# A change to a kernel

A Trainium2 kernel in raw Bass. Each change is traced through the code before it is run; then its result is given, and at the end why.

## The inputs

From the reference program:

~~~python
kernel_name = 'mk_seq_preln_d4_jaxref_r8_d91d40'
~~~

The reference program's inputs, by name, type and shape:

~~~text
L0_attn_x: float32 [4, 512, 128]
L0_attn_w_qkv: float32 [384, 128]
L0_attn_w_o: float32 [128, 128]
L0_ffn_q_node_w: float32 [15, 128]
L0_ffn_q_node_b: float32 [15]
L0_ffn_q_w1: float32 [16, 128, 64]
L0_ffn_q_b1: float32 [16, 64]
L0_ffn_q_w2: float32 [16, 64, 128]
L0_ffn_q_b2: float32 [16, 128]
L0_ffn_k_node_w: float32 [15, 128]
L0_ffn_k_node_b: float32 [15]
L0_ffn_k_w1: float32 [16, 128, 64]
L0_ffn_k_b1: float32 [16, 64]
L0_ffn_k_w2: float32 [16, 64, 128]
L0_ffn_k_b2: float32 [16, 128]
L0_ffn_v_node_w: float32 [15, 128]
L0_ffn_v_node_b: float32 [15]
L0_ffn_v_w1: float32 [16, 128, 64]
L0_ffn_v_b1: float32 [16, 64]
L0_ffn_v_w2: float32 [16, 64, 128]
L0_ffn_v_b2: float32 [16, 128]
L1_attn_Wq: float32 [128, 128]
L1_attn_Wk: float32 [128, 128]
L1_attn_Wv: float32 [128, 128]
L1_attn_Wout: float32 [128, 128]
L1_attn_bout: float32 [128]
L1_ffn_router_w: float32 [128, 16]
L1_ffn_router_b: float32 [16]
L1_ffn_w_gate: float32 [16, 128, 176]
L1_ffn_w_up: float32 [16, 128, 176]
L1_ffn_w_down: float32 [16, 176, 128]
L1_ffn_sw_gate: float32 [128, 176]
L1_ffn_sw_up: float32 [128, 176]
L1_ffn_sw_down: float32 [176, 128]
L2_attn_in_proj_w: float32 [256, 128]
L2_attn_conv_w: float32 [128, 1, 4]
L2_attn_conv_b: float32 [128]
L2_attn_x_proj_w: float32 [33, 128]
L2_attn_dt_proj_w: float32 [128, 1]
L2_attn_dt_proj_b: float32 [128]
L2_attn_A_log: float32 [128, 16]
L2_attn_out_proj_w: float32 [128, 128]
L2_ffn_Wg: float32 [128, 8]
L2_ffn_W1: float32 [8, 128, 256]
L2_ffn_W2: float32 [8, 128, 256]
L2_ffn_W3: float32 [8, 256, 128]
L3_attn_W_in: float32 [128, 128]
L3_attn_b_in: float32 [128]
L3_attn_W_gx: float32 [128, 128]
L3_attn_b_gx: float32 [128]
L3_attn_W_ga: float32 [128, 128]
L3_attn_b_ga: float32 [128]
L3_attn_a_param: float32 [128]
L3_attn_W_out: float32 [128, 128]
L3_attn_b_out: float32 [128]
L3_ffn_weight: float32 [8, 128, 128]
L3_ffn_bias: float32 [8, 128]
L3_ffn_router_weight: float32 [8, 128]
L3_ffn_router_bias: float32 [8]
~~~

## The kernel

This version passes the check below. Parts that the changes do not touch are left out, as marked.

~~~python
from contextlib import ExitStack
import numpy as np
import concourse.bass as bass
from concourse import mybir
F32 = mybir.dt.float32
BF16 = mybir.dt.bfloat16
U32 = mybir.dt.uint32
ALU = mybir.AluOpType
ACT = mybir.ActivationFunctionType
AX = mybir.AxisListType
P = 128
D = 128
NB, S = 4, 512
TT = S // P
NT = NB * TT
NTOK = NB * S
EPS = 1e-5
DEPTH, LEAF_W = 4, 64
LEAVES, NODES = 2 ** DEPTH, 2 ** DEPTH - 1
HCH = LEAVES * LEAF_W // P
OFF_PATH = 2.0 ** 60
SCALE0 = float(np.float32(1.0) / np.sqrt(D).astype(np.float32))
HEADS, DH = 16, 8
SCALE1 = float(DH ** (-0.25))
GROUPS = HEADS // 4
PARTS = 3
MROW = PARTS * PARTS * DH
KSTACK = 96
E1, F1, K1 = 16, 176, 2
F1R = F1 - P
CAP = int(np.ceil(1.25 * NTOK * K1 / E1))
NPAIR = E1 // 2
PT = 2 * CAP // P
SKIP = float(1 << 20)
NSTATE, DCONV = 16, 4
E2, H2 = 8, 256
E3 = 8
TREES = ("q", "k", "v")
# ... lines 39 to 67 left out
    before = np.triu(np.ones((P, P), np.float32), 1)
# ... lines 69 to 74 left out
def build(nc, a, out, upto=99):
    with ExitStack() as ctx:
        held = {}
        ctx.enter_context(nc.allow_non_contiguous_dma(reason="a bias goes one element to a partition"))
        def sb(name, shape, dt=F32):
            return ctx.enter_context(nc.sbuf_tensor("sb_" + name, shape, dt))
        def sem(name):
            if name not in held:
                held[name] = ctx.enter_context(nc.semaphore(name))
            return held[name]
        psum = ctx.enter_context(nc.psum_tensor("psum", [P, 8, S], F32))
# ... lines 86 to 88 left out
        sumrow, before, iota = sb("sumrow", [P, 4]), sb("before", [P, P], BF16), sb("iota", [P, 16])
# ... lines 90 to 99 left out
        WIDE = sb("wide", [P, 6 * LEAVES * LEAF_W])
# ... lines 101 to 122 left out
        dt_w, dt_b = sb("dt_w", [P, 1]), sb("dt_b", [P, 1])
        a_neg = sb("a_neg", [P, NSTATE])
        dt_rep = sb("dt_rep", [P, P])
        wg2 = sb("wg2", [P, E2])
        W_IN, W_GX, W_GA, W_OUT = range(4)
# ... lines 128 to 142 left out
        SCR = 15360
        scr = sb("scr", [P, SCR])
        def view(at, n, dt=F32):
            return scr[:, at:at + n] if dt is F32 else scr[:, at:at + n].bitcast(dt)
# ... lines 147 to 151 left out
        lt = view(10756, S)
        part_r, part_b = view(12288, S)[0:2 * NSTATE], view(12800, S // 2, BF16)[0:2 * NSTATE]
        hidden = view(0, HCH * S).rearrange("p (c s) -> p c s", c=HCH)
        qT0, kT0, v0 = view(4096, S), view(4608, S), view(5120, S)
# ... lines 156 to 175 left out
        def by_expert(at):
            return view(at, NT * E1).rearrange("p (t e) -> p t e", t=NT)
        def by_choice(n, dt=F32):
            return view(5632 + n * K1 * NT, K1 * NT, dt).rearrange("p (k t) -> p k t", k=K1)
# ... lines 180 to 196 left out
        def batches(at):
            return view(at, NB * S).rearrange("p (b s) -> p b s", b=NB)
        def ring(at, n):
            return view(at, n * S).rearrange("p (r s) -> p r s", r=n)
# ... lines 201 to 203 left out
        RB, RC = 4, 4
# ... lines 205 to 209 left out
        q_bounce = nc.dram_tensor("q_bounce", [HEADS, PARTS, DH, S], BF16, kind="Internal").ap()
        k_bounce = nc.dram_tensor("k_bounce", [HEADS, PARTS, DH, S], BF16, kind="Internal").ap()
        expert_in = nc.dram_tensor("expert_in", [E1 * CAP, D], F32, kind="Internal").ap()
        expert_out = nc.dram_tensor("expert_out", [E1 * CAP, D], F32, kind="Internal").ap()
        x_ready, ln_done = sem("x_ready"), sem("ln_done")
        GTILES = 4 * TT
        STACKS, BOUNCES = 16 * PARTS * (1 + PARTS), 16 * 2 * PARTS
        stacked, max_stacked = ([sem(f"{n}{g}") for g in range(GROUPS)] for n in ("stacked", "max_stacked"))
        PAIR_LOADS = 16 * 5
# ... lines 219 to 221 left out
        def x_before(stage):
            return NB * (stage + 1)
        def outs_before(stage):
            return NB * (FFN0, FFN1, ATTN2, ATTN3).index(stage)
        setup = sem("setup")
        SETUP = ("eye_b", "hid1", "logits1", "chosen1", "places1", "dt_rep", "a_neg", "xpad", "logits2", "apar", "apar_8", "apar_16", "logits3", "wparts")
        def turn(k, b):
            return b + NB * (k - 1)
        def run_tiles(engine, steps):
            per = 2 * PT
            def turn_of(u, begin):
                for c in range(per):
                    for k, step in enumerate(steps):
                        if step is None:
                            continue
                        if c >= k:
                            step(u, c - k, per * u + c - k, begin)
                        elif not begin:
                            step(u - 1, per + c - k, per * (u - 1) + per + c - k, False)
            turn_of(0, True)
# ... lines 242 to 265 left out
            def column(name):
                return a[name].rearrange("(n o) -> n o", o=1)
            def load(group, dst, src):
                sp.dma_start(dst, src).then_inc(sem(group), 16)
# ... lines 270 to 309 left out
            def bounce(b):
                sp.wait_ge(sem("kparts_ready"), b + 1)
                for i in range(PARTS):
                    sp.dma_start(q_bounce[:, i], qparts[:, i, :]).then_inc(sem("bounced"), 16)
                    sp.dma_start(k_bounce[:, i], kparts[:, i, :]).then_inc(sem("bounced"), 16)
                sp.wait_ge(sem("bounced"), (b + 1) * BOUNCES)
            def stack(b, g):
                hs = slice(4 * g, 4 * g + 4)
                for j in range(PARTS):
                    rows_j = slice(PARTS * DH * j, PARTS * DH * (j + 1))
                    sp.dma_start(qstack[rows_j, hs, :], q_bounce[hs].rearrange("h i d s -> (i d) h s")).then_inc(stacked[g], 16)
                    for i in range(PARTS):
                        r = DH * (PARTS * j + i)
                        sp.dma_start(kstack[r:r + DH, hs, :], k_bounce[hs, j].rearrange("h d s -> d h s")).then_inc(stacked[g], 16)
            def stack_maxima(b, g):
                n = GROUPS * b + g
                sp.wait_ge(sem("max_rows_ready"), n + 1)
                for i in range(PARTS):
                    sp.dma_start(qstack[96 + i:97 + i, 4 * g:4 * g + 4, :],
                                 max_rows[4 * i:4 * i + 4, g % 2, :]).then_inc(max_stacked[g], 16)
            def stack_batch(b, first, last):
                for g in range(GROUPS):
                    n = GROUPS * b + g
                    if g == 0 or not last:
                        if g >= 1 or not first:
                            sp.wait_ge(sem("scoresT1"), n * GTILES)
                        stack(b, 3) if g == 0 else stack(b + 1, g - 1)
                    if g < GROUPS - 1 or not last:
                        stack_maxima(*((b, g + 1) if g < GROUPS - 1 else (b + 1, 0)))
                    if g == 0 and not last:
                        bounce(b + 1)
# ... lines 341 to 358 left out
            def load_experts(q):
                es, r = slice(2 * q, 2 * q + 2), q % 2
                for at, n in ((0, "gate"), (F1, "up")):
                    sp.dma_start(gate_up[:, r, :, at:at + F1], a[f"L1_ffn_w_{n}"][es].rearrange("e d f -> d e f")).then_inc(x_loaded[r], 16)
                for k, (lo, hi) in enumerate(((0, P), (P, F1))):
                    sp.dma_start(down_[0:hi - lo, r, :, k, :],
                                 a["L1_ffn_w_down"][es].rearrange("e f d -> f e d")[lo:hi]).then_inc(x_loaded[r], 16)
# ... lines 366 to 380 left out
        def _(pool):
# ... lines 382 to 407 left out
            with pool.Fori(0, NB) as b:
                for n in range(NSTATE):
                    if n == 0:
                        pool.wait_ge(sem("dtx_taken"), b + 1)
                    pool.wait_ge(sem("b_spread"), b * NSTATE + n + 1)
                    if n >= RB:
                        pool.wait_ge(sem("scanned"), b * NSTATE + n - RB + 1)
                    nc.gpsimd.tensor_tensor(drive[:, n % RB, :], dtx_now[:], bcast_b[:, n % RB, :], ALU.mult).then_inc(sem("drive_ready"), 1)
        @block.tensor
        def _(pe):
            def bank(n, m=S):
                return psum[:, n, 0:m]
            def mm(out_, w, r, start=True, stop=True, **kw):
                return nc.tensor.matmul(out_, w, r, start=start, stop=stop, **kw)
            def layer_norm(s):
                n = NB * s
                def subtract_mean(b):
                    pe.wait_ge(x_ready, n + b + 1)
                    if b >= 2:
                        pe.wait_ge(sem("ln_squared"), n + b - 1)
                    mm(bank(b % 2), center[:], x[:, b, :]).then_inc(sem("ln_centered"), 1)
                def variance(b):
                    pe.wait_ge(sem("ln_squared"), n + b + 1)
                    if b >= 2:
                        pe.wait_ge(sem("ln_std"), n + b - 1)
                    for t in range(TT):
                        m = mm(psum[:, 2 + b % 2, t:t + 1], squares[:, b % 2, t * P:(t + 1) * P], mean[:, 0:1],
                               skip_group_check=True)
                    m.then_inc(sem("ln_var"), 1)
                def spread_rstd(b):
                    pe.wait_ge(sem("ln_diag"), n + b + 1)
                    if b >= 2:
                        pe.wait_ge(ln_done, n + b - 1)
                    mm(bank(4 + b % 2), ones[:], diag[:, b % 2, :]).then_inc(sem("ln_spread"), 1)
# ... lines 442 to 452 left out
            def stage_norm(s):
                layer_norm(s)
                pe.wait_ge(ln_done, NB * s + NB)
# ... lines 456 to 515 left out
                        def attend(t):
                            pe.wait_ge(sem("probs0"), b * TT + t + 1)
                            if t >= 2:
                                pe.wait_ge(sem("probsT0"), b * TT + t - 1)
                            for k in range(TT):
                                m = nc.tensor.transpose(psum[:, (2, 6)[t % 2], k * P:(k + 1) * P], probs0[:, t % 2, k * P:(k + 1) * P], eye[:])
                            m.then_inc(sem("probs_turned0"), 1)
# ... lines 523 to 530 left out
            def project_q(b):
                mm(bank(6), wT[:, WQ1, :], h[:, b, :]).then_inc(sem("qkv1_done"), 1)
            def project_k(b):
                pe.wait_ge(sem("qparts_ready"), b + 1)
                mm(bank(6), wT[:, WK1, :], h[:, b, :]).then_inc(sem("qkv1_done"), 1)
            def project_v(b):
                pe.wait_ge(sem("kparts_ready"), b + 1)
                mm(bank(6), wT[:, WV1, :], h[:, b, :]).then_inc(sem("qkv1_done"), 1)
            def turn_v(b):
                pe.wait_ge(sem("vT_ready"), b + 1)
                for t in range(TT):
                    m = nc.tensor.transpose(psum[:, 6, t * P:(t + 1) * P], vT1[:, t * P:(t + 1) * P], eye[:])
                m.then_inc(sem("v_turned"), 1)
            def score_for_max(b, g, i, first):
                j, t = divmod(i, TT)
                n = GROUPS * b + g
                if i == 0:
                    pe.wait_ge(stacked[g], (b + 1) * STACKS)
                if i >= 2 or not first:
                    pe.wait_ge(sem("maxed"), n * GTILES + i - 1)
                mm(bank(i % 2), qstack[0:96, 4 * g + j, t * P:(t + 1) * P], kstack[0:96, 4 * g + j, :]).then_inc(sem("scores1"), 1)
            def turn_maxima(b, g):
                n = GROUPS * b + g
                pe.wait_ge(sem("maxparts_ready"), n + 1)
                for t in range(TT):
                    m = mm(psum[0:4 * PARTS, 6, t * P:(t + 1) * P], maxparts[:, g % 2, t].rearrange("p i j -> p (i j)"), eye_b[:],
                           skip_group_check=True)
                m.then_inc(sem("max_turned"), 1)
            def score(b, g, i, first):
                kt, j = divmod(i, 4)
                n = GROUPS * b + g
                if i == 0:
                    pe.wait_ge(max_stacked[g], (b + 1) * 16 * PARTS)
                if i >= 2 or not first:
                    pe.wait_ge(sem("exp1"), n * GTILES + i - 1)
                mm(bank(2 + i % 2), kstack[:, 4 * g + j, kt * P:(kt + 1) * P], qstack[:, 4 * g + j, :]).then_inc(sem("scoresT1"), 1)
            def values(b, g, kt, first):
                n = GROUPS * b + g
                pe.wait_ge(sem("exp1"), n * GTILES + 4 * kt + 4)
                if kt == 0:
                    pe.wait_ge(sem("v_ready"), n + 1)
                    if not first:
                        pe.wait_ge(sem("head_raw_ready"), n)
                for j in range(4):
                    m = mm(psum[32 * j:32 * j + 32, 4, :], v32[:, kt, 4 * g + j, :], expT[:, kt % 2, j, :],
                           kt == 0, kt == TT - 1, tile_position=(0, 32 * j))
                m.then_inc(sem("keys_added"), 1)
            def sum_by_token(b, g):
                n = GROUPS * b + g
                pe.wait_ge(sem("head_raw_ready"), n + 1)
                if not (isinstance(b, int) and n == 0):
                    pe.wait_ge(sem("head_out_ready"), n)
                for t in range(TT):
                    m = mm(psum[:, 5, 4 * t:4 * t + 4], head_raw[:, t * P:(t + 1) * P], sumrow[:], skip_group_check=True)
                m.then_inc(sem("sums_by_token"), 1)
            def spread_inverse(b, g):
                n = GROUPS * b + g
                pe.wait_ge(sem("inv_rows_ready"), n + 1)
                for t in range(TT):
                    m = mm(psum[:, 5, t * P:(t + 1) * P], inv_rows[:, t].rearrange("p j c -> p (j c)"), eye[:], skip_group_check=True)
                m.then_inc(sem("inverse_spread"), 1)
            def project(b, g):
                n = GROUPS * b + g
                pe.wait_ge(sem("head_out_ready"), n + 1)
                if g == 0:
                    pe.wait_ge(x_ready, b + x_before(ATTN1))
                mm(bank(7), woT[:, g, :], head_out, g == 0, g == GROUPS - 1).then_inc(sem("attn_out1"), 1)
            def attend_batch(b, first, last):
                for g in range(GROUPS):
# ... lines 600 to 602 left out
                    for kt in range(TT):
                        for j in range(4):
# ... lines 605 to 608 left out
                            if j == 1 and kt >= 1:
                                values(b, g, kt - 1, begin)
                            elif j == 1 and not begin:
                                values(*prev, TT - 1, False)
                        if kt == 0 and (g < GROUPS - 1 or not last):
# ... lines 614 to 659 left out
            def turn_logits(k, b, n):
                pe.wait_ge(sem("route_logits"), turn(k, b) + 1)
                for t in range(TT):
                    m = nc.tensor.transpose(psum[:, 1, t * P:(t + 1) * P], lt[:, t * P:(t + 1) * P], eye[:])
                m.then_inc(sem("route_logits_turned"), 1)
            def turn_weights(k, b, n):
                pe.wait_ge(sem("route_weights"), turn(k, b) + 1)
                for t in range(TT):
                    m = nc.tensor.transpose(psum[0:n, 3, t * P:(t + 1) * P], weight[:, t, 0:n], eye[:])
                m.then_inc(sem("route_weights_turned"), 1)
# ... lines 670 to 702 left out
                    m = mm(psum[:, 0, (t + 1) * E1:NT * E1].rearrange("p (t e) -> p t e", t=later), ones_b[:],
                           chosen1[:, t, :].unsqueeze(1).broadcast_to([P, later, E1]), False, t == NT - 2, skip_group_check=True)
                m.then_inc(sem("counted1"), 1)
                for b in range(1, NB):
                    shared(b)
                def tile(c):
                    p, j = divmod(c, PT)
                    if j == PT // 2:
                        return ((slice(0, P // 2), p, 0), (slice(P // 2, P), p, 1))
                    return ((slice(0, P), p, j // (PT // 2 + 1)),)
                def turn_in(u, c, n, begin):
                    r = c // PT
                    if c % PT == 0:
                        pe.wait_ge(x_loaded[r], PAIR_LOADS * (u + 1))
                    if c >= 2 or not begin:
                        pe.wait_ge(sem("xT1_ready"), n - 1)
                    nc.tensor.transpose(psum[:, c % 2, 0:P], x_in[:, r, c % PT, :], eye[:]).then_inc(sem("x1_turned"), 1)
                def gate_and_up(u, c, n, begin):
                    pe.wait_ge(sem("xT1_ready"), n + 1)
                    if c >= 2 or not begin:
                        pe.wait_ge(sem("hid1_ready"), n - 1)
                    for rows_, p, e in tile(c):
                        m = mm(psum[rows_, 2 + c % 2, 0:2 * F1], xT_in[:, c % 2, rows_], gate_up[:, p, e, :],
                               tile_position=(0, rows_.start))
                    m.then_inc(sem("up1_done"), 1)
                def turn_hidden(u, c, n, begin):
                    pe.wait_ge(sem("hid1_ready"), n + 1)
                    if c >= 2 or not begin:
                        pe.wait_ge(sem("hidT1_ready"), n - 1)
                    for k in range(2):
                        m = nc.tensor.transpose(psum[:, 4 + c % 2, k * P:(k + 1) * P], hid_rows[:, c % 2, k * P:(k + 1) * P], eye[:])
                    m.then_inc(sem("hid1_turned"), 1)
                def down(u, c, n, begin):
                    pe.wait_ge(sem("hidT1_ready"), n + 1)
                    if c >= 2 or not begin:
                        pe.wait_ge(sem("y1_ready"), n - 1)
                    for rows_, p, e in tile(c):
                        for k in range(2):
                            m = mm(psum[rows_, 6 + c % 2, 0:D], hidT[:, c % 2, k, rows_], down_[:, p, e, k, :], k == 0, k == 1,
                                   tile_position=(0, rows_.start))
                    m.then_inc(sem("y1_done"), 1)
                pe.wait_ge(sem("shared_added"), NB)
                run_tiles(pe, (turn_in, gate_and_up, turn_hidden, down))
                for b in range(NB):
                    pe.wait_ge(sem("combined"), b + 1)
                    if b >= 2:
                        pe.wait_ge(x_ready, x_before(FFN1) + b - 1)
                    for t in range(TT):
                        m = nc.tensor.transpose(psum[:, 6 + b % 2, t * P:(t + 1) * P], gathered[:, b * TT + t, 0, :], eye[:])
                    m.then_inc(sem("batch_out"), 1)
            if upto >= ATTN2:
                stage_norm(ATTN2)
                pe.wait_ge(sem("ffn1_loaded"), 16 * N_FFN1)
                pe.wait_ge(setup, SETUP.index("xpad") + 1)
                def convolve(b):
                    pe.wait_ge(sem("xin_ready"), b + 1)
                    if b >= 2:
                        pe.wait_ge(sem("xconv_ready"), b - 1)
                    for k in range(DCONV):
                        m = mm(bank(4 + b % 2), conv_diag[:, k, :], xpad[:, b, k:k + S], k == 0, k == DCONV - 1)
                    m.then_inc(sem("conv_ready"), 1)
                def state_inputs(b):
                    pe.wait_ge(sem("xconv_ready"), b + 1)
                    if b >= 1:
                        pe.wait_ge(sem("bc_parts"), b)
                    mm(bank(6), wT[:, WSSM, :], xconv[:, b, :])
                    mm(bank(7), dt_rep[:], xconv[:, b, :]).then_inc(sem("ssm_done"), 1)
                for b in range(NB):
                    if b >= 2:
                        pe.wait_ge(sem("xin_ready"), b - 1)
                        pe.wait_ge(sem("zgate_ready"), b - 1)
                    mm(bank(b % 2), wT[:, WX2, :], h[:, b, :])
                    mm(bank(2 + b % 2), wT[:, WZ2, :], h[:, b, :]).then_inc(sem("proj2_done"), 1)
                    if b >= 1:
                        convolve(b - 1)
                    if b >= 2:
                        state_inputs(b - 2)
                convolve(NB - 1)
                state_inputs(NB - 2)
                state_inputs(NB - 1)
                pe.wait_ge(sem("dtx_ready"), NB)
                def add_state(b, n):
                    pe.wait_ge(sem("read_ready"), b * NSTATE + n + 1)
                    mm(bank(6), eye[:], read[:, n % 2, :], n == 0, n == NSTATE - 1).then_inc(sem("y_added"), 1)
                def project_out(b):
                    pe.wait_ge(sem("ygate_ready"), b + 1)
                    mm(bank(7), wT[:, WOUT2, :], ygate[:]).then_inc(sem("batch_out"), 1)
                def states(b, begin):
                    for n in range(NSTATE):
                        if n >= 2 or not begin:
                            pe.wait_ge(sem("b_spread"), b * NSTATE + n - 1)
                        mm(bank(n % 2), pick[:, n, :], wparts[:, b, :]).then_inc(sem("b_done"), 1)
                        if n >= RC or not begin:
                            pe.wait_ge(sem("read_ready"), b * NSTATE + n - RC + 1)
                        mm(bank(2 + n % RC), pick[:, NSTATE + n, :], wparts[:, b, :]).then_inc(sem("c_done"), 1)
                        if n == 1 and not begin:
                            project_out(b - 1)
                        if n >= 2:
                            add_state(b, n - 2)
                    add_state(b, NSTATE - 2)
                    add_state(b, NSTATE - 1)
                states(0, True)
                with pe.Fori(1, NB) as b:
                    states(b, False)
                project_out(NB - 1)
            if upto >= FFN2:
                stage_norm(FFN2)
                pe.wait_ge(sem("ffn2_loaded"), 64)
                with pe.Fori(0, NB) as b:
                    pe.wait_ge(x_ready, b + x_before(FFN2))
                    mm(psum[0:E2, 0, :], wg2[:], h[:, b, :]).then_inc(sem("route_scored"), 1)
                    turn_logits(1, b, E2)
                    turn_weights(1, b, E2)
                    pe.wait_ge(sem("route_parts"), turn(1, b) + 1)
                    NC = 2 * E2
                    def down2(i):
                        e, k = divmod(i, 2)
                        pe.wait_ge(sem("hid2_ready"), b * NC + i + 1)
                        m = mm(bank(7), w3_2[:, e, k, :], hid0[:, i % 2, :], i == 0, i == NC - 1)
                        m.then_inc(sem("down2_done"), 1)
                    for i in range(NC):
                        e, k = divmod(i, 2)
                        s0 = 2 * (i % 2)
                        if i >= 2:
                            pe.wait_ge(sem("gact2_ready"), b * NC + i - 1)
                            pe.wait_ge(sem("prod2_ready"), b * NC + i - 1)
                        mm(bank(s0), w1_2[:, e, k * P:(k + 1) * P], h[:, b, :])
                        mm(bank(s0 + 1), w2_2[:, e, k * P:(k + 1) * P], h[:, b, :]).then_inc(sem("up2_done"), 1)
                        if k == 0:
                            if e >= 2:
                                pe.wait_ge(sem("hid2_ready"), b * NC + 2 * (e - 1))
                            mm(bank(4 + e % 2), pick[:, e, :], wparts[:, b, :]).then_inc(sem("weights_spread"), 1)
                        if i >= 1:
                            down2(i - 1)
                    down2(NC - 1)
            if upto >= ATTN3:
                stage_norm(ATTN3)
                pe.wait_ge(sem("attn3_loaded"), 16 * 9)
                with pe.Fori(0, NB) as b:
                    pe.wait_ge(x_ready, b + x_before(ATTN3))
                    mm(bank(0), w_3[:, W_IN, :], h[:, b, :]).then_inc(sem("proj3_done"), 1)
                    pe.wait_ge(sem("xw_ready"), b + 1)
                    mm(bank(1), w_3[:, W_GX, :], xw)
                    mm(bank(2), w_3[:, W_GA, :], xw).then_inc(sem("proj3_done"), 1)
                    pe.wait_ge(sem("state3_ready"), b + 1)
                    mm(bank(7), w_3[:, W_OUT, :], st3).then_inc(sem("batch_out"), 1)
            if upto >= FFN3:
                stage_norm(FFN3)
                pe.wait_ge(sem("ffn3_loaded"), 48)
                with pe.Fori(0, NB) as b:
                    pe.wait_ge(x_ready, b + x_before(FFN3))
                    mm(psum[0:E3, 0, :], wT[:, WROUT3, 0:E3], h[:, b, :]).then_inc(sem("route_scored"), 1)
                    turn_logits(2, b, E3)
                    turn_weights(2, b, E3)
                    pe.wait_ge(sem("route_parts"), turn(2, b) + 1)
                    mm(bank(7), bias3[0:E3, :], sel3[0:E3, :], True, False)
                    for e in range(E3):
                        r = e % 2
                        if e >= 2:
                            pe.wait_ge(sem("picked_ready"), b * E3 + e - 1)
                        mm(bank(4 + r), pick[:, e, :], wparts[:, b, :]).then_inc(sem("weights_spread"), 1)
                        if e >= 1:
                            pe.wait_ge(sem("picked_ready"), b * E3 + e)
                            mm(bank(7), w_e3[:, e - 1, :], picked[:, (e - 1) % 2, :], False, False).then_inc(sem("y3_added"), 1)
                    pe.wait_ge(sem("picked_ready"), b * E3 + E3)
                    mm(bank(7), w_e3[:, E3 - 1, :], picked[:, (E3 - 1) % 2, :], False, True).then_inc(sem("y3_added"), 1)
            pe.wait_ge(x_ready, x_before(min(upto, 7) + 1))
            for b in range(NB):
                for t in range(TT):
                    m = nc.tensor.transpose(psum[:, b, t * D:(t + 1) * D], x[:, b, t * P:(t + 1) * P], eye[:])
                m.then_inc(sem("x_turned"), 1)
        @block.scalar
        def _(act):
            def bank(n, m=S):
                return psum[:, n, 0:m]
            def f(out_, in_, func, **kw):
                return nc.scalar.activation(out_, in_, func, **kw)
            def layer_norm(s):
                n = NB * s
                for b in range(NB + 1):
                    if b < NB:
                        act.wait_ge(sem("ln_centered"), n + b + 1)
                        if b >= 2:
                            act.wait_ge(sem("ln_var"), n + b - 1)
                        f(centered[:, b, :], bank(b % 2), ACT.Copy)
                        f(squares[:, b % 2, :], bank(b % 2), ACT.Square).then_inc(sem("ln_squared"), 1)
                    if b >= 1:
                        act.wait_ge(sem("ln_var"), n + b)
                        f(ln_std_t[:, b - 1, :], psum[:, 2 + (b - 1) % 2, 0:TT], ACT.Sqrt, bias=eps[:]).then_inc(sem("ln_std"), 1)
            act.wait_ge(sem("cleared"), 5)
            for k in range(3):
                act.wait_ge(sem("w_turned"), k + 1)
                f(wT[:, 4 * k:4 * k + 4, :], bank(4 + k).rearrange("p (n d) -> p n d", n=4), ACT.Copy).then_inc(sem("wT_ready"), 1)
            layer_norm(ATTN0)
            act.wait_ge(sem("attn0_mm"), 1)
            f(value_sum[:], psum[:, 0, 0:NB], ACT.Copy).then_inc(sem("attn0_out"), 1)
            act.wait_ge(sem("attn0_mm"), 2)
            f(attn0[:], psum[:, 1, 0:NB], ACT.Copy).then_inc(sem("attn0_out"), 1)
            if upto >= FFN0:
                layer_norm(FFN0)
# ... lines 903 to 916 left out
                    def copy_turned(t):
                        act.wait_ge(sem("probs_turned0"), b * TT + t + 1)
                        f(probsT0[:, :, t * P:(t + 1) * P], bank((2, 6)[t % 2]).rearrange("p (k q) -> p k q", k=TT),
                          ACT.Copy).then_inc(sem("probsT0"), 1)
# ... lines 921 to 929 left out
            def copy_vT(b):
                act.wait_ge(sem("qkv1_done"), 3 * b + 3)
                f(vT1, bank(6), ACT.Copy).then_inc(sem("vT_ready"), 1)
            def copy_max_rows(b, g):
                n = GROUPS * b + g
                act.wait_ge(sem("max_turned"), n + 1)
                if not (isinstance(b, int) and n < 2):
                    act.wait_ge(max_stacked[(g + 2) % GROUPS], (b + g // 2) * 16 * PARTS)
                f(max_rows[0:4 * PARTS, g % 2, :], psum[0:4 * PARTS, 6, :], ACT.Copy).then_inc(sem("max_rows_ready"), 1)
            def copy_heads(b, g):
                n = GROUPS * b + g
                act.wait_ge(sem("keys_added"), (n + 1) * TT)
                if not (isinstance(b, int) and n == 0):
                    act.wait_ge(sem("head_out_ready"), n)
                f(head_raw, bank(4), ACT.Copy).then_inc(sem("head_raw_ready"), 1)
# ... lines 945 to 984 left out
                def copy_in(u, c, n, begin):
                    act.wait_ge(sem("x1_turned"), n + 1)
                    if c >= 2 or not begin:
                        act.wait_ge(sem("up1_done"), n - 1)
                    f(xT_in[:, c % 2, :], psum[:, c % 2, 0:P], ACT.Copy).then_inc(sem("xT1_ready"), 1)
                def gate(u, c, n, begin):
                    act.wait_ge(sem("up1_done"), n + 1)
                    if c >= 2 or not begin:
                        act.wait_ge(sem("hid1_ready"), n - 1)
                    f(gate_act[:, c % 2, :], psum[:, 2 + c % 2, 0:F1], ACT.Silu).then_inc(sem("gate1_ready"), 1)
                def copy_out(u, c, n, begin):
                    r = c // PT
                    act.wait_ge(sem("y1_done"), n + 1)
                    if c % PT == 0 and not begin:
                        act.wait_ge(y_stored[r], 16 * u)
                    f(y_rows[:, r, c % PT, :], psum[:, 6 + c % 2, 0:D], ACT.Copy).then_inc(sem("y1_ready"), 1)
                run_tiles(act, (copy_in, gate, None, copy_out))
            if upto >= ATTN2:
# ... lines 1003 to 1006 left out
                def conv_silu(b):
                    act.wait_ge(sem("conv_ready"), b + 1)
                    f(xconv[:, b, :], bank(4 + b % 2), ACT.Silu, bias=conv_b[:]).then_inc(sem("xconv_ready"), 1)
# ... lines 1010 to 1026 left out
                def states(b, begin):
                    if not begin:
                        act.wait_ge(sem("drive_ready"), b * NSTATE)
                    f(dtx_now[:], dtx[:, b, :], ACT.Copy).then_inc(sem("dtx_taken"), 1)
                    for n in range(NSTATE):
                        r = n % RB
                        act.wait_ge(sem("b_done"), b * NSTATE + n + 1)
                        if n >= RB or not begin:
                            act.wait_ge(sem("drive_ready"), b * NSTATE + n - RB + 1)
                            act.wait_ge(sem("scanned"), b * NSTATE + n - RB + 1)
                        f(bcast_b[:, r, :], bank(n % 2), ACT.Copy).then_inc(sem("b_spread"), 1)
                        f(decay[:, r, :], dt[:, b, :], ACT.Exp, scale=a_neg[:, n:n + 1]).then_inc(sem("decay_ready"), 1)
# ... lines 1039 to 1041 left out
            if upto >= FFN2:
                layer_norm(FFN2)
                act.wait_ge(setup, SETUP.index("logits2") + 1)
                NC = 2 * E2
# ... lines 1046 to 1085 left out
        def _(dve):
            v = nc.vector
            def bank(n, m=S):
                return psum[:, n, 0:m]
            class Steps:
                def __init__(self, name, b, per, before=0):
                    self.sem, self.b, self.per, self.n, self.before = sem(name), b, per, 0, before
                def did(self, instruction):
                    instruction.then_inc(self.sem, 1)
                    self.n += 1
                def wait(self):
                    dve.wait_ge(self.sem, self.b * self.per + (self.before + self.n))
                def then(self, instruction_of):
                    self.wait()
                    self.did(instruction_of())
                def end(self):
                    assert self.n == self.per, self.n
# ... lines 1103 to 1118 left out
            def add_to_x(b, n):
                v.tensor_tensor(x[:, b, :], bank(n), x[:, b, :], ALU.add).then_inc(x_ready, 1)
# ... lines 1121 to 1155 left out
            def cut(b, tag, src, scale, parts, rem):
                st = Steps(tag + "_step", b, PARTS)
                st.did(v.tensor_scalar(parts(0), src, scale, None, ALU.mult))
                st.then(lambda: v.scalar_tensor_tensor(rem, src, scale, parts(0), ALU.mult, ALU.subtract))
                st.then(lambda: v.tensor_copy(parts(1), rem))
                st.wait()
                st.end()
                v.tensor_tensor(parts(2), rem, parts(1), ALU.subtract).then_inc(sem(tag + "parts_ready"), 1)
            def cut_q(b):
                dve.wait_ge(sem("qkv1_done"), 3 * b + 1)
                if not (isinstance(b, int) and b == 0):
                    dve.wait_ge(sem("bounced"), b * BOUNCES)
                cut(b, "q", bank(6), SCALE1, lambda i: qparts[:, i, :], qrem)
            def cut_k(b):
                dve.wait_ge(sem("qkv1_done"), 3 * b + 2)
                if not (isinstance(b, int) and b == 0):
                    dve.wait_ge(sem("bounced"), b * BOUNCES)
                    dve.wait_ge(stacked[GROUPS - 1], b * STACKS)
                cut(b, "k", bank(6), SCALE1, lambda i: kparts[:, i, :], krem)
            def values_by_token(b):
                dve.wait_ge(sem("v_turned"), b + 1)
                v.tensor_copy(vtok, bank(6).rearrange("p (t h d) -> p t h d", t=TT, h=HEADS)).then_inc(sem("vtok_ready"), 1)
            def place_values(b, g):
                hs = slice(4 * g, 4 * g + 4)
                dve.wait_ge(sem("vtok_ready"), b + 1)
                if not (isinstance(b, int) and b == 0):
                    dve.wait_ge(sem("keys_added"), (GROUPS * (b - 1) + g + 1) * TT)
                v.tensor_copy(v32[:, :, hs, 0:DH], vtok[:, :, hs, :]).then_inc(sem("v_ready"), 1)
            def maximum(b, g, i):
                j, t = divmod(i, TT)
                dve.wait_ge(sem("scores1"), (GROUPS * b + g) * GTILES + i + 1)
                v.reduce_max(headmax[:, g % 2, t, j:j + 1], bank(i % 2), AX.X).then_inc(sem("maxed"), 1)
            def cut_maxima(b, g):
                n = GROUPS * b + g
                dve.wait_ge(sem("maxed"), (n + 1) * GTILES)
                if not (isinstance(b, int) and n < 2):
                    dve.wait_ge(sem("max_turned"), n - 1)
                cut(n, "max", headmax[:, g % 2], -1.0, lambda i: maxparts[:, g % 2, :, i, :], maxrem[:, g % 2])
            def invert_sums(b, g):
                n = GROUPS * b + g
                dve.wait_ge(sem("sums_by_token"), n + 1)
                v.reciprocal(sum_inv, psum[:, 5, 0:4 * TT].rearrange("p (t j) -> p t j", t=TT)).then_inc(sem("sum_inv_ready"), 1)
                dve.wait_ge(sem("sum_inv_ready"), n + 1)
                v.tensor_copy(inv_rows, sum_inv.unsqueeze(3).broadcast_to([P, TT, 4, 32])).then_inc(sem("inv_rows_ready"), 1)
            def divide_heads(b, g):
                n = GROUPS * b + g
                dve.wait_ge(sem("inverse_spread"), n + 1)
                if not (isinstance(b, int) and n == 0):
                    dve.wait_ge(sem("attn_out1"), n)
                v.tensor_tensor(head_out, head_raw, bank(5), ALU.mult).then_inc(sem("head_out_ready"), 1)
            def add_attention(b):
                dve.wait_ge(sem("attn_out1"), GROUPS * b + GROUPS)
                v.scalar_tensor_tensor(x[:, b, :], bank(7), bout1[:], x[:, b, :], ALU.add, ALU.add).then_inc(x_ready, 1)
# ... lines 1209 to 1261 left out
            def weight_parts(k, b, src, n):
                st = Steps("k_step", turn(k, b), 4, NB * (PARTS + 4))
                st.did(v.tensor_copy(wparts[0:n, b, :], src))
                st.then(lambda: v.tensor_tensor(part_r[0:n, :], src, wparts[0:n, b, :], ALU.subtract))
                st.then(lambda: v.tensor_copy(part_b[0:n, :], part_r[0:n, :]))
                st.then(lambda: v.tensor_copy(wparts[32:32 + n, b, :], part_b[0:n, :]))
                st.end()
                v.tensor_tensor(wparts[64:64 + n, b, :], part_r[0:n, :], part_b[0:n, :], ALU.subtract).then_inc(sem("route_parts"), 1)
            def two_best(st, n, of):
                st.did(v.memset(top_f[:, :, 0:4], 0.0))
                for t in range(TT):
                    st.did(v.max(top[:, t, :], of(t)))
                st.wait()
                st.did(v.memset(top_f[:, :, 4:8], 0.0))
                for t in range(TT):
                    st.did(v.max_index(top_at[:, t, :], top[:, t, :], of(t)))
                st.then(lambda: v.tensor_copy(top_f[:, :, 0:2], top_at[:, :, 0:2]))
                st.wait()
            def clear_logits(stage, k):
                dve.wait_ge(ln_done, NB * stage + NB)
                v.memset(lt, 0.0).then_inc(setup, 1)
            def best(n, t, k):
                return iota[:, 0:n], top_f[:, t, k:k + 1]
# ... lines 1285 to 1292 left out
                def each(per_tile):
                    return per_tile.unsqueeze(2).broadcast_to([P, NT, E1])
# ... lines 1295 to 1322 left out
                def shared_products(b):
                    for n, (src, gates_, dst, rr) in enumerate(((5, shared_act0, shared_hid0, slice(0, P)),
                                                                (6, shared_act1, shared_hid1, slice(0, F1R)))):
                        dve.wait_ge(sem("shared_gate"), 2 * b + n + 1)
                        dve.wait_ge(sem("shared_up"), 2 * b + 2)
                        if b >= 1:
                            dve.wait_ge(sem("shared_out"), b)
                        m = v.tensor_tensor(dst[rr], psum[rr, src, :], gates_[rr], ALU.mult)
                    m.then_inc(sem("shared_hid"), 1)
                def add_shared(b):
                    dve.wait_ge(sem("shared_out"), b + 1)
                    v.tensor_tensor(x[:, b, :], bank(7), x[:, b, :], ALU.add).then_inc(sem("shared_added"), 1)
# ... lines 1335 to 1341 left out
                st.then(lambda: v.tensor_scalar(beyond, place, float(CAP), None, ALU.is_ge))
                st.did(v.scalar_tensor_tensor(gather_f, place, float(CAP - 1), base, ALU.min, ALU.add))
                st.did(v.scalar_tensor_tensor(pair_weight, place, float(CAP), pair_weight, ALU.is_lt, ALU.mult))
                st.did(v.tensor_tensor(scatter_f, place, base, ALU.add))
                st.then(lambda: v.scalar_tensor_tensor(scatter_f, beyond, SKIP, scatter_f, ALU.mult, ALU.add))
                st.then(lambda: v.tensor_copy(gather_at, gather_f))
                st.end()
                v.tensor_copy(scatter_at, scatter_f).then_inc(setup, 1)
                for b in range(1, NB):
                    add_shared(b - 1)
                    shared_products(b)
                add_shared(NB - 1)
                def hidden_rows(u, c, n, begin):
                    dve.wait_ge(sem("gate1_ready"), n + 1)
                    if c >= 2 or not begin:
                        dve.wait_ge(sem("hid1_turned"), n - 1)
                    v.tensor_tensor(hid_rows[:, c % 2, 0:F1], psum[:, 2 + c % 2, F1:2 * F1], gate_act[:, c % 2, :],
                                    ALU.mult).then_inc(sem("hid1_ready"), 1)
                def copy_hidden(u, c, n, begin):
                    dve.wait_ge(sem("hid1_turned"), n + 1)
                    if c >= 2 or not begin:
                        dve.wait_ge(sem("y1_done"), n - 1)
                    v.tensor_copy(hidT[:, c % 2], psum[:, 4 + c % 2, 0:2 * P].rearrange("p (f t) -> p f t", f=2)).then_inc(sem("hidT1_ready"), 1)
                run_tiles(dve, (None, hidden_rows, copy_hidden, None))
                def combine(b):
                    dve.wait_ge(gathered_sem[b], 16 * K1 * TT)
                    for t in range(b * TT, (b + 1) * TT):
                        m = v.tensor_scalar(gathered[:, t, 0, :], gathered[:, t, 0, :], pair_weight[:, 0, t:t + 1], None, ALU.mult)
                    m.then_inc(sem("max_step"), 1)
                    dve.wait_ge(sem("max_step"), NB * GROUPS * PARTS + b + 1)
                    for t in range(b * TT, (b + 1) * TT):
                        m = v.scalar_tensor_tensor(gathered[:, t, 0, :], gathered[:, t, 1, :], pair_weight[:, 1, t:t + 1],
                                                   gathered[:, t, 0, :], ALU.mult, ALU.add)
                    m.then_inc(sem("combined"), 1)
                def add_routed(b):
                    dve.wait_ge(sem("batch_out"), b + outs_before(FFN1) + 1)
                    add_to_x(b, 6 + b % 2)
                for b in range(NB):
                    combine(b)
                    if b >= 1:
                        add_routed(b - 1)
                add_routed(NB - 1)
            if upto >= ATTN2:
                layer_norm(ATTN2)
                dve.wait_ge(sem("wT_ready"), 3)
                v.tensor_scalar(dt_rep[:], ones[:], wT[:, WSSM, 2 * NSTATE:2 * NSTATE + 1], None, ALU.mult).then_inc(setup, 1)
                dve.wait_ge(sem("act_setup"), 2)
                v.tensor_scalar(a_neg[:], a_neg[:], -1.0, None, ALU.mult).then_inc(setup, 1)
                for k in range(DCONV):
                    v.tensor_scalar(conv_diag[:, k, :], eye[:], conv_w[:, k:k + 1], None, ALU.mult)
                v.memset(xpad[:, :, 0:DCONV - 1], 0.0).then_inc(setup, 1)
                for b in range(NB):
                    dve.wait_ge(sem("ssm_done"), b + 1)
                    v.tensor_scalar(dtv[:, b, :], bank(7), dt_w[:], dt_b[:], ALU.mult, ALU.add).then_inc(sem("dtv_ready"), 1)
                    bcp = psum[0:2 * NSTATE, 6, :]
                    st = Steps("k_step", b, 4, NB * PARTS)
                    st.did(v.tensor_copy(wparts[0:32, b, :], bcp))
                    st.then(lambda: v.tensor_tensor(part_r, bcp, wparts[0:32, b, :], ALU.subtract))
                    st.then(lambda: v.tensor_copy(part_b, part_r))
                    st.then(lambda: v.tensor_copy(wparts[32:64, b, :], part_b))
                    st.end()
                    v.tensor_tensor(wparts[64:96, b, :], part_r, part_b, ALU.subtract).then_inc(sem("bc_parts"), 1)
                for b in range(NB):
                    dve.wait_ge(sem("dtl_step"), 2 * NB + b + 1)
                    dve.wait_ge(sem("dtv_ready"), b + 1)
                    v.scalar_tensor_tensor(dt[:, b, :], dtv[:, b, :], 0.0, dtl[:, b, :], ALU.max, ALU.add).then_inc(sem("dt_ready"), 1)
                for b in range(NB):
                    dve.wait_ge(sem("dt_ready"), b + 1)
                    v.tensor_tensor(dtx[:, b, :], dt[:, b, :], xconv[:, b, :], ALU.mult).then_inc(sem("dtx_ready"), 1)
                def scan(b, n, begin):
                    i = b * NSTATE + n
                    dve.wait_ge(sem("decay_ready"), i + 1)
                    dve.wait_ge(sem("drive_ready"), i + 1)
                    if n >= RB or not begin:
                        dve.wait_ge(sem("read_ready"), i - RB + 1)
                    v.tensor_tensor_scan(state[:, n % RB, :], decay[:, n % RB, :], drive[:, n % RB, :], 0.0,
                                         ALU.mult, ALU.add).then_inc(sem("scanned"), 1)
                def read_state(b, n, begin):
                    i = b * NSTATE + n
                    dve.wait_ge(sem("c_done"), i + 1)
                    if n >= 2 or not begin:
                        dve.wait_ge(sem("y_added"), i - 1)
                    dve.wait_ge(sem("scanned"), i + 1)
                    v.tensor_tensor(read[:, n % 2, :], bank(2 + n % RC), state[:, n % RB, :], ALU.mult).then_inc(sem("read_ready"), 1)
                def gate_batch(b, begin):
                    dve.wait_ge(sem("y_added"), b * NSTATE + NSTATE)
                    dve.wait_ge(sem("zgate_ready"), NB)
                    v.tensor_tensor(ygate[:], bank(6), zgate[:, b, :], ALU.mult).then_inc(sem("ygate_ready"), 1)
                def add_batch(b):
                    dve.wait_ge(sem("batch_out"), b + outs_before(ATTN2) + 1)
                    add_to_x(b, 7)
                def states(b, begin):
                    for n in range(NSTATE + 1):
                        if n < NSTATE:
                            scan(b, n, begin)
                        if n == 1 and not begin:
                            gate_batch(b - 1, False)
                        if n >= 1:
                            read_state(b, n - 1, begin)
                        if n == 4 and not begin:
                            add_batch(b - 1)
                states(0, True)
                with dve.Fori(1, NB) as b:
                    states(b, False)
                gate_batch(NB - 1, False)
                add_batch(NB - 1)
            if upto >= FFN2:
                layer_norm(FFN2)
                clear_logits(FFN2, 2)
                NC = 2 * E2
                with dve.Fori(0, NB) as b:
                    dve.wait_ge(sem("route_logits_turned"), turn(1, b) + 1)
                    st = Steps("q_step", b, R2_STEPS, Q_STEPS + R1_STEPS)
                    two_best(st, E2, lambda t: psum[:, 1, t * P:t * P + E2])
                    v.tensor_tensor(small[:, 0, :], top[:, :, 1], top[:, :, 0], ALU.subtract).then_inc(sem("route_shift"), 1)
                    dve.wait_ge(sem("route_exp"), turn(1, b) + 1)
                    st.did(v.tensor_scalar(small[:, 2, :], small[:, 1, :], 1.0, None, ALU.add))
                    st.then(lambda: v.reciprocal(small[:, 3, :], small[:, 2, :]))
                    st.then(lambda: v.tensor_tensor(small[:, 4, :], small[:, 1, :], small[:, 3, :], ALU.mult))
                    st.wait()
                    for t in range(TT):
                        for k, dst in ((0, weight), (1, prob)):
                            i, at = best(E2, t, k)
                            st.did(v.tensor_scalar(dst[:, t, 0:E2], i, at, small[:, 3 + k, t:t + 1], ALU.is_equal, ALU.mult))
                    st.wait()
                    for t in range(TT):
                        m = v.tensor_tensor(weight[:, t, 0:E2], weight[:, t, 0:E2], prob[:, t, 0:E2], ALU.add)
                        if t < TT - 1:
                            st.did(m)
                    st.end()
                    m.then_inc(sem("route_weights"), 1)
                    dve.wait_ge(sem("route_weights_turned"), turn(1, b) + 1)
                    weight_parts(1, b, psum[0:E2, 3, :], E2)
                    for i in range(NC):
                        e, k = divmod(i, 2)
                        s0, r = 2 * (i % 2), i % 2
                        dve.wait_ge(sem("gact2_ready"), b * NC + i + 1)
                        v.tensor_tensor(prod0[:, r, :], bank(s0 + 1), gact0[:, r, :], ALU.mult).then_inc(sem("prod2_ready"), 1)
                        dve.wait_ge(sem("weights_spread"), b * E2 + e + 1)
                        if i >= 2:
                            dve.wait_ge(sem("down2_done"), b * NC + i - 1)
                        dve.wait_ge(sem("prod2_ready"), b * NC + i + 1)
                        v.tensor_tensor(hid0[:, r, :], bank(4 + e % 2), prod0[:, r, :], ALU.mult).then_inc(sem("hid2_ready"), 1)
                    dve.wait_ge(sem("down2_done"), b * NC + NC)
                    add_to_x(b, 7)
            if upto >= ATTN3:
                layer_norm(ATTN3)
                dve.wait_ge(sem("act_setup"), 5)
                v.scalar_tensor_tensor(a_par[:, 1:2], a_par[:, 0:1], 0.0, a_par[:, 1:2], ALU.max, ALU.add).then_inc(setup, 1)
                dve.wait_ge(setup, SETUP.index("apar") + 1)
                v.tensor_scalar(a_par[:, 2:3], a_par[:, 1:2], -8.0, None, ALU.mult).then_inc(setup, 1)
                v.tensor_scalar(a_par[:, 3:4], a_par[:, 1:2], -16.0, None, ALU.mult).then_inc(setup, 1)
                with dve.Fori(0, NB) as b:
                    dve.wait_ge(sem("gx_ready"), b + 1)
                    st = Steps("max_step", b, 2, NB * GROUPS * PARTS + NB)
                    st.did(v.tensor_tensor(gx, gx, xw, ALU.mult))
                    dve.wait_ge(sem("drv_ready"), b + 1)
                    st.then(lambda: v.tensor_tensor(gx, gx, drv, ALU.mult))
                    st.wait()
                    st.end()
                    v.tensor_tensor_scan(st3, dec, gx, 0.0, ALU.mult, ALU.add).then_inc(sem("state3_ready"), 1)
                    dve.wait_ge(sem("batch_out"), b + outs_before(ATTN3) + 1)
                    v.scalar_tensor_tensor(x[:, b, :], bank(7), b_3[:, W_OUT:W_OUT + 1], x[:, b, :], ALU.add, ALU.add).then_inc(x_ready, 1)
            if upto >= FFN3:
                layer_norm(FFN3)
                clear_logits(FFN3, 3)
                v.memset(wparts[:], 0.0).then_inc(setup, 1)
                dve.wait_ge(setup, SETUP.index("wparts") + 1)
                with dve.Fori(0, NB) as b:
                    dve.wait_ge(sem("route_logits_turned"), turn(2, b) + 1)
                    st = Steps("q_step", b, 15, Q_STEPS + R1_STEPS + NB * R2_STEPS)
                    two_best(st, E3, lambda t: psum[:, 1, t * P:t * P + E3])
                    for t in range(TT):
                        i, at = best(E3, t, 0)
                        st.did(v.tensor_scalar(chosen[:, t, 0:E3], i, at, None, ALU.is_equal))
                    st.wait()
                    st.end()
                    for t in range(TT):
                        i, at = best(E3, t, 1)
                        m = v.scalar_tensor_tensor(weight[:, t, 0:E3], i, at, chosen[:, t, 0:E3], ALU.is_equal, ALU.add)
                    m.then_inc(sem("route_weights"), 1)
                    dve.wait_ge(sem("route_weights_turned"), turn(2, b) + 1)
                    v.tensor_copy(sel3[0:E3, :], psum[0:E3, 3, :])
                    v.tensor_copy(wparts[0:E3, b, :], psum[0:E3, 3, :]).then_inc(sem("route_parts"), 1)
                    for e in range(E3):
                        r = e % 2
                        dve.wait_ge(sem("weights_spread"), NB * E2 + b * E3 + e + 1)
                        if e >= 2:
                            dve.wait_ge(sem("y3_added"), b * E3 + e - 1)
                        v.tensor_tensor(picked[:, r, :], h[:, b, :], bank(4 + r), ALU.mult).then_inc(sem("picked_ready"), 1)
                    dve.wait_ge(sem("y3_added"), b * E3 + E3)
                    add_to_x(b, 7)
N_CLEARED = 19
N_FFN1 = 3 + 2 + 2 + 2
def kernel(**inputs):
    import concourse.bacc as bacc
    from concourse.bass_utils import run_bass_kernel_spmd
    nc = bacc.Bacc("TRN2", target_bir_lowering=False, num_devices=1)
    arrays = {name: np.ascontiguousarray(value) for name, value in {**inputs, **shape_constants()}.items()}
    args = {name: nc.dram_tensor(name, value.shape, mybir.dt.from_np(value.dtype), kind="ExternalInput").ap()
            for name, value in arrays.items()}
    out = nc.dram_tensor("out", (NTOK, D), F32, kind="ExternalOutput").ap()
    build(nc, args, out)
    result = run_bass_kernel_spmd(nc, [arrays], core_ids=[0])
    return result.results[0]["out"].reshape(NB, S, D)
~~~

## The check

Each version is built for the chip and then run in the instruction-level simulator with its race detector on. The run must end, and the outputs must be finite and agree with the reference within bounds. A version can fail by a data race, a semaphore race, a deadlock, NaN or inf, wrong values, a read of memory that it has not written, or a refusal by the build. The simulator fills memory that was never written with NaN and refuses most reads of bytes that still belong to an earlier tile.

## Change 1, to the kernel above

~~~diff
--- before.py
+++ after.py
@@ -795,15 +795,17 @@
                         if n >= RC or not begin:
                             pe.wait_ge(sem("read_ready"), b * NSTATE + n - RC + 1)
                         mm(bank(2 + n % RC), pick[:, NSTATE + n, :], wparts[:, b, :]).then_inc(sem("c_done"), 1)
-                        if n == 1 and not begin:
+                        if n == RC and not begin:
                             project_out(b - 1)
-                        if n >= 2:
-                            add_state(b, n - 2)
-                    add_state(b, NSTATE - 2)
-                    add_state(b, NSTATE - 1)
+                        if n >= RC:
+                            add_state(b, n - RC)
+                        elif not begin:
+                            add_state(b - 1, NSTATE + n - RC)
                 states(0, True)
                 with pe.Fori(1, NB) as b:
                     states(b, False)
+                for n in range(NSTATE - RC, NSTATE):
+                    add_state(NB - 1, n)
                 project_out(NB - 1)
             if upto >= FFN2:
                 stage_norm(FFN2)
@@ -1434,11 +1436,11 @@
                     for n in range(NSTATE + 1):
                         if n < NSTATE:
                             scan(b, n, begin)
-                        if n == 1 and not begin:
+                        if n == RC and not begin:
                             gate_batch(b - 1, False)
                         if n >= 1:
                             read_state(b, n - 1, begin)
-                        if n == 4 and not begin:
+                        if n == 2 * RC and not begin:
                             add_batch(b - 1)
                 states(0, True)
                 with dve.Fori(1, NB) as b:
~~~

### Trace

1. The diff, hunk by hunk.
   - PE `states`: `project_out(b - 1)` moves from n == 1 to n == RC, which is 4. It writes bank 7 and waits on `ygate_ready`.
   - PE `states`: `add_state` lags by 4 trips instead of 2. In trips 0..3 of a later batch it handles states 12..15 of batch b-1. The two closing `add_state` calls are gone. Touched: bank 6, `read`, `read_ready`, `y_added`.
   - PE after the Fori: states 12..15 of batch 3 are added before `project_out(NB - 1)`.
   - DVE `states`: `gate_batch(b - 1)` moves from n == 1 to n == 4. It reads bank 6 and increments `ygate_ready`.
   - DVE `states`: `add_batch(b - 1)` moves from n == 4 to n == 8. It reads bank 7 and waits on `batch_out`.

2. Counts of `add_state`. Batch 0 adds states 0..11 in trips 4..15. Each batch 1..3 adds four old and twelve new, 16 in all. The tail adds four. The total is 12 + 48 + 4 = 64 = 4 × 16, in state order. So `y_added` value i + 1 still means that global state i has been added. Each state is added once, with start at n == 0 and stop at n == 15.

3. Is `read` still safe with two slots and a lag of 4? The slot is `read[:, n % 2, :]`. `read_state` waits `y_added >= i - 1` before writing, so state i - 2, the previous user of the slot, has been added. `add_state` waits `read_ready >= i + 1`. No overwrite can occur. The ring did not grow, however, so DVE may lead PE's additions by only two states, and the liveness of each wait has to be traced.

4. Batch 0, begin = True, first trips. PE trips 0..3 issue `b_done` 1..4 and `c_done` 1..4 with no additions; trips 2 and 3 wait `b_spread >= 1` and `>= 2`. ACT supplies these once `b_done` arrives, as n < RB needs neither `scanned` nor `drive_ready`. DVE does scan 0, scan 1, read 0, scan 2, read 1, scan 3, then read 2, which waits `y_added >= 1`. PE trip 4 waits `b_spread >= 3` and `read_ready >= 1`. Both are met, and `add_state(0, 0)` needs only `read_ready >= 1`. DVE is released.

5. Batch 0, middle trip. `read_state(0, k)` needs `y_added >= k - 1`, which is the addition of state k - 2 at PE trip k + 2. For k = 8 that is trip 10. It waits `b_spread >= 9` and `read_ready >= 7`. The first needs ACT's spread of state 8, with `drive_ready` and `scanned` at 5. DVE has completed reads 0..7 and scans through 9. All are available, so the steady state moves.

6. Batch 0, last trips. `read_state(0, 14)` needs `y_added >= 13`, and `read_state(0, 15)` needs 14. These additions now sit in trips 0 and 1 of PE's batch 1. Does PE reach them? Trip 0 waits `b_spread >= 15` and `read_ready >= 13`; reads 0..12 are complete and also 13, which needed only 12 additions. Trip 1 waits `b_spread >= 16` and `read_ready >= 14`. ACT's spread of state 15 needs `scanned >= 12`. All are met, so DVE finishes batch 0. Bank 2 is rewritten in trip 0 only after read 12, its last reader, so that bank is ordered too.

7. Batch 1, opening. ACT waits `drive_ready >= 16`. Pool forms drive 15 from `b_spread` 16 and `scanned` 12, so this is met. ACT then refreshes `dtx_now`, increments `dtx_taken`, and spreads state 16 once `b_done >= 17` and the ring conditions at 13 are met. DVE trip 0 scans state 16 on `read_ready >= 13`. DVE trip 1 scans 17 and reads 16, which needs `c_done >= 17` and `y_added >= 15`. That last value comes from `add_state(0, 14)` in PE trip 2. PE trip 2 waits `b_spread >= 17` and `read_ready >= 15`, and the addition waits `read_ready >= 15`. All are available.

8. DVE trip 2 scans 18 and reads 17 on `y_added >= 16`. This is `add_state(0, 15)` in PE trip 3, behind `b_spread >= 18` and `read_ready >= 16`. Read 15 is complete, so batch 0's 16 additions are all in. `y_added` stands at 16.

9. DVE trip 3. The order in the body is `scan(b, 3, begin)`, no gate because n is 3, then `read_state(b, 2, begin)`. The scan of state 19 waits `decay_ready >= 20` and `drive_ready >= 20`, which the other queues can supply, and `read_ready >= 16`, which DVE's own read 15 has met. For the read, i = 18, so it waits `y_added >= 17`. That increment belongs to global state 16, which is `add_state(1, 0)`. Where does PE issue it?

10. PE trip 4 of batch 1: it waits `b_spread >= 19`, issues `b_done`, waits `read_ready >= 17` (read 16 is complete), and issues `c_done`. Then comes `if n == RC and not begin: project_out(b - 1)`, and only afterwards `add_state(b, n - RC)`, that is `add_state(1, 0)`. `project_out(0)` begins with `pe.wait_ge(sem("ygate_ready"), b + 1)`, so it waits `ygate_ready >= 1`.

11. Can anything else raise `ygate_ready`? The printed increment is in `gate_batch`. DVE calls it for batch 0 at trip 4, after the whole of trip 3. Trip 3 includes the read that waits `y_added >= 17`. Its own condition, `y_added >= 16`, already holds, but the in-order DVE queue never arrives there. The Trainium skill's TensorE page states that matmuls start and complete in program order; only LDWEIGHTS may be pulled ahead, so the addition of state 16 cannot pass the stopped `project_out`. Its VectorE and PSUM pages state strict FIFO for DVE.

12. The cycle is therefore closed: DVE at `read_state(1, 2)` waits for PE's `add_state(1, 0)`; PE is ahead of it at `project_out(0)`, waiting for DVE's `gate_batch(0)`, which lies behind `read_state(1, 2)`. No timing avoids it, since every value involved is a fixed count. ACT and Pool only run up to their ring limits and stop too.

13. Remaining places. Bank 6 restarts with `add_state(b, 0)` only after the `ygate_ready` wait, so `gate_batch` would have finished reading it; there is no conflict. Bank 7: `add_batch(b - 1)` at DVE trip 8 precedes the next batch's gate, and PE's next `project_out` waits for that gate, so that reuse is ordered. Shapes and operands are unchanged. `b - 1` as a loop expression is already used by `project_out(b - 1)`.

14. Weighing. Batch 0 runs cleanly, and no race or wrong address was found ahead of the stall. In batch 1 the circular wait is certain on every schedule. The forecast is a hang of PE and DVE in the first trip of the `Fori(1, NB)` loop of the state-space stage.

Verdict before the run: it deadlocks (chance of passing: 2 in 100).

### Result

The version deadlocked.

~~~text
DeadlockException: Deadlock detected!
simulate(): machine quiescent with 13 timeline(s) still parked — deadlock:
  Core 0: PE waits for DVE, DVE waits for PE.
  The program has branches, so an instruction said to be still to come may never run.
  Core 0: PE is stuck at I-3488 (Matmult, kernel.py:421): ygate_ready (Sem214) is 0 and must be >= 1. DVE I-7510 (TensorTensor, kernel.py:1431) would add 1, but comes 8 instructions after I-7494, where DVE is stuck; 1 more instruction would add to it.
  Core 0: DVE is stuck at I-7494 (EventSemaphore, just before kernel.py:1427): y_added (Sem213) is 16 and must be >= 17. PE I-3450 (Matmult, kernel.py:421) adds 1 on each pass of its loop, and PE is stuck in that loop at I-3488; 19 more instructions would add to it.
  Core 0: ACT is stuck at I-5379 (EventSemaphore, just before kernel.py:881): b_done (Sem210) is 21 and must be >= 22. PE I-3438 (Matmult, kernel.py:421) adds 1 on each pass of its loop, and PE is stuck in that loop at I-3488; 15 more instructions would add to it.
  Core 0: SP is stuck at I-459 (DMACopy, kernel.py:378): out_rows (Sem139) is 0 and must be >= 1. ACT I-5659 (Activation, kernel.py:881) would add 1, but comes 172 instructions after I-5379, where ACT is stuck; 3 more instructions would add to it.
  Core 0: PL is stuck at I-737 (EventSemaphore, just before kernel.py:415): b_spread (Sem143) is 21 and must be >= 22. ACT I-5335 (Activation, kernel.py:881) adds 1 on each pass o
~~~

## Trying a fix

Steps 9 to 12 found this fault: PE at I-3488 waits for `ygate_ready` >= 1, DVE at I-7494 for `y_added` >= 17. `gate_batch(b - 1, False)` must precede `read_state(b, 2, begin)`; DVE trip 3 provides that place, whereas moving `project_out` behind the new addition would overwrite bank 6.

~~~diff
--- before.py
+++ after.py
@@ -1437,5 +1437,5 @@
                         if n < NSTATE:
                             scan(b, n, begin)
-                        if n == RC and not begin:
+                        if n == RC - 1 and not begin:
                             gate_batch(b - 1, False)
                         if n >= 1:
~~~

In DVE trip 3 the gate needs `y_added` 16, supplied by PE trip 3, whose `read_ready` 16 and `b_spread` 18 are both obtainable. The gate then releases `project_out(0)`, state 16 is added, and the read waiting for 17 proceeds. The lag of four, the counts and the tail stay. `ygate` and bank 7 are still ordered by `add_batch` in trip 8. The remaining risk is a fault in the longer lag that the stall hid; none shows in the printed waits. Chance of passing: 94 in 100.

The patched version passed the check.

The run confirms that the earlier gate cures the fault; on a chip the patched version was not run. The patch adds no order: `read_state(b, 1, begin)` in DVE trip 2 already waits for the 16 old additions. It gives up one trip of the change's gate delay and keeps the lag of four. A `read` ring of more slots would be another place, but its declaration lies in left-out lines. The case for bank 6 was not tested.

## Why change 1 failed

The deciding rule is the code's fixed counts on in-order queues: a read whose slot is freed only by an addition behind the projection cannot come before the gate that releases that projection. Before the change the gate stood at n == 1, ahead of the blocking read. The Trainium skill's TensorE page gives matmuls in program order and a strict FIFO for VectorE, so a chip would hang too (not run).

The trace in hindsight. The forecast was right, and steps 9 to 12 decided it.

Step 11, "Its VectorE and PSUM pages state strict FIFO for DVE", is better sourced from the TensorE and PSUM pages.

Step 12, "ACT and Pool only run up to their ring limits", is false. ACT waits for `b_done` 22 with 21 issued (16 + 5), and Pool for `b_spread` 22 with 21. For state 21 ACT's `scanned` wait needs only 18, while `scanned` is 20, so the stopped supply from PE holds both. The patched version passed with the four-trip lag intact; no second fault showed behind the hang.

To carry over. When additions are delayed across a batch boundary while their operand ring does not grow, walk both in-order queues through the first trips of the next batch. Check that the instruction releasing the projection comes before any read whose slot is freed only by an addition behind that projection.
